# A change to a kernel

A Trainium2 kernel in Tile for eight cores. Each change is traced through the code before it is run; then its result is given, and at the end why.

## The inputs

From the reference program:

~~~python
kernel_name = 'mk_xattn_seq_d1_seqx_r4_6f484b'
~~~

The reference program's inputs, by name, type and shape, before any split over the cores:

~~~text
x: bfloat16 [16, 256, 256]
ctx_1024: bfloat16 [16, 256, 256]
L0_xattn_sa_wq: bfloat16 [256, 256]
L0_xattn_sa_bq: bfloat16 [256]
L0_xattn_sa_wk: bfloat16 [256, 256]
L0_xattn_sa_bk: bfloat16 [256]
L0_xattn_sa_wv: bfloat16 [256, 256]
L0_xattn_sa_bv: bfloat16 [256]
L0_xattn_sa_wo: bfloat16 [256, 256]
L0_xattn_sa_bo: bfloat16 [256]
L0_xattn_ca_wq: bfloat16 [256, 256]
L0_xattn_ca_bq: bfloat16 [256]
L0_xattn_ca_wk: bfloat16 [256, 256]
L0_xattn_ca_bk: bfloat16 [256]
L0_xattn_ca_wv: bfloat16 [256, 256]
L0_xattn_ca_bv: bfloat16 [256]
L0_xattn_ca_wo: bfloat16 [256, 256]
L0_xattn_ca_bo: bfloat16 [256]
L0_xattn_ln1_g: bfloat16 [256]
L0_xattn_ln1_b: bfloat16 [256]
L0_xattn_ln2_g: bfloat16 [256]
L0_xattn_ln2_b: bfloat16 [256]
L0_xattn_ln3_g: bfloat16 [256]
L0_xattn_ln3_b: bfloat16 [256]
L0_xattn_router_w: bfloat16 [256, 8]
L0_xattn_router_b: bfloat16 [8]
L0_xattn_e_w1: bfloat16 [8, 256, 1024]
L0_xattn_e_b1: bfloat16 [8, 1024]
L0_xattn_e_w2: bfloat16 [8, 1024, 256]
L0_xattn_e_b2: bfloat16 [8, 256]
~~~

## The kernel

This version passes the check below. Parts that the changes do not touch are left out, as marked.

~~~python
from concourse import bass, mybir
import concourse.tile as tile
from concourse.libnrt import PhysicalAddress, get_dma_mask_from_physical, logical_to_physical_core_id
from concourse.masks import make_identity
F32 = mybir.dt.float32
BF = mybir.dt.bfloat16
F16 = mybir.dt.float16
I32 = mybir.dt.int32
U32 = mybir.dt.uint32
ACT = mybir.ActivationFunctionType
ALU = mybir.AluOpType
AX = mybir.AxisListType
ET = mybir.EngineType
H, HD, D, FF, E = 16, 16, 256, 1024, 8
SHIFT = 20.0
REC_LO, REC_HI = 1e-30, 1e28
def input_shard_spec():
    c = ("core_a", "core_b", "hbm")
    return {"x": (c, None, None), "ctx_1024": (c, None, None)}
def kernel(tc, ins, outs):
    nc = tc.nc
    P = 128
    NT = 4
    T = NT * P
    NS = 2 * T
    out = outs[0]
    I = lambda n: ins["L0_xattn_" + n]
    import contextlib
    with contextlib.ExitStack() as st:
# ... lines 30 to 33 left out
        ident = cp.tile([P, P], BF, name="ident")
        make_identity(nc, ident[:])
        ones = cp.tile([P, P], BF, name="ones")
        nc.vector.memset(ones[:], 1.0)
        msk = cp.tile([P, 8], F32, name="msk")
# ... lines 39 to 43 left out
        mhalf = cp.tile([P, 2], F32, name="mhalf")
        nc.vector.memset(mhalf[:], -0.5)
        shiftc = cp.tile([P, 1], F32, name="shiftc")
        nc.vector.memset(shiftc[:], -SHIFT)
        e0 = cp.tile([P, P], BF, name="e0")
        nc.vector.memset(e0[:], 0.0)
        nc.vector.memset(e0[0:1, :], 1.0)
        def load_w(name, eng):
            t = cp.tile([P, 2, D], BF, name="w_" + name)
            eng.dma_start(out=t[:], in_=I(name).rearrange("(a p) f -> p a f", p=P))
            return t
        tload = cp.tile([1, 1], F32, name="tload")
        nc.scalar.activation(tload[:], shiftc[0:1, :], ACT.Exp)
        x_sb = cp.tile([P, NT, D], BF, name="in_x")
        c_sb = cp.tile([P, NT, D], BF, name="in_c")
        xv = ins["x"].rearrange("b (i p) d -> p b i d", p=P)
        cv = ins["ctx_1024"].rearrange("b (i p) d -> p b i d", p=P)
        W = {}
        bc = {}
        def load_bc(n, eng, width=D):
            t = cp.tile([P, width], BF, name="bc_" + n)
            eng.dma_start(out=t[:], in_=I(n)[:].partition_broadcast(P))
            bc[n] = t
        cols0 = cp.tile([6, P], BF, name="cols0")
        COLS_A = ("ca_bq", "ln1_g", "ln1_b", "ln2_g", "ln2_b")
        colsA = cp.tile([10, P], BF, name="colsA")
        colsB = cp.tile([64, P], BF, name="colsB")
        def load_col(t, j, n, eng):
            eng.dma_start(out=t[2 * j:2 * j + 2, :], in_=I(n).rearrange("(a p) -> a p", p=P))
# ... lines 73 to 77 left out
        nc.scalar.dma_start(out=x_sb[:, 2:4], in_=xv[:, 1])
        W["sa_wv"] = load_w("sa_wv", nc.sync)
        load_bc("sa_bv", nc.sync)
        nc.sync.dma_start(out=c_sb[:, 0:2], in_=cv[:, 0])
        nc.sync.dma_start(out=c_sb[:, 2:4], in_=cv[:, 1])
# ... lines 83 to 86 left out
        rw = cp.tile([P, 2, E], BF, name="rw")
        b2 = cp.tile([E, D], BF, name="b2")
        W["ca_wq"], W["ca_wo"], W["ca_wv"] = (cp.tile([P, 2, D], BF, name="w_" + n) for n in ("ca_wq", "ca_wo", "ca_wv"))
        for n, w in (("ca_bv", D), ("ca_bo", D), ("ln3_g", D), ("ln3_b", D), ("router_b", E)):
            bc[n] = cp.tile([P, w], BF, name="bc_" + n)
        def load_rest():
            for j, n in enumerate(COLS_A):
                load_col(colsA, j, n, nc.sync)
            for n in ("ca_wq", "ca_wv", "ca_wo"):
                nc.sync.dma_start(out=W[n][:], in_=I(n).rearrange("(a p) f -> p a f", p=P))
                if n == "ca_wv":
                    nc.sync.dma_start(out=bc["ca_bv"][:], in_=I("ca_bv")[:].partition_broadcast(P))
            for n in ("ca_bo", "router_b", "ln3_g", "ln3_b"):
                nc.sync.dma_start(out=bc[n][:], in_=I(n)[:].partition_broadcast(P))
            nc.sync.dma_start(out=rw[:], in_=I("router_w").rearrange("(a p) e -> p a e", p=P))
            nc.sync.dma_start(out=b2[:], in_=I("e_b2")[:, :])
            nc.sync.dma_start(out=colsB[:], in_=I("e_b1").rearrange("e (a p) -> (e a) p", p=P))
        w1 = [cp.tile([P, 2, FF], BF, name=f"w1_{e}") for e in range(E)]
        w2 = [cp.tile([P, 8, D], BF, name=f"w2_{e}") for e in range(E)]
        st.enter_context(tc.manual_schedule(engines={ET.PE, ET.Activation, ET.DVE, ET.Pool}))
        ident16 = cp.tile([P, P], F16, name="ident16")
        tri = cp.tile([P, P], BF, name="tri")
        iota_s = cp.tile([P, T], F16, name="iota_s")
        iota_e = cp.tile([P, E], F32, name="iota_e")
        sid = cp.tile([P, NS // P], F32, name="sid")
        def late_consts():
            nc.gpsimd.tensor_copy(ident16[:], ident[:])
            nc.gpsimd.affine_select(out=tri[:], in_=ones[:], compare_op=ALU.is_gt, fill=0.0,
                                    base=0, pattern=[[1, P]], channel_multiplier=-1)
            nc.gpsimd.iota(iota_s[:], pattern=[[1, T]], base=1, channel_multiplier=0,
                           allow_small_or_imprecise_dtypes=True)
            nc.gpsimd.iota(iota_e[:], pattern=[[1, E]], base=0, channel_multiplier=0,
                           allow_small_or_imprecise_dtypes=True)
            nc.gpsimd.iota(sid[:], pattern=[[P, NS // P]], base=1, channel_multiplier=1,
                           allow_small_or_imprecise_dtypes=True)
            nc.gpsimd.memset(Vc[:, :, :, HD:HD + 1], 1.0)
        cneg = cp.tile([P, 4, P], BF, name="cneg")
# ... lines 124 to 126 left out
        colS = cp.tile([P, 6], F32, name="colS")
        colA = cp.tile([P, 10], F32, name="colA")
        colB = cp.tile([P, 64], F32, name="colB")
        CB = {n: 2 * j for j, n in enumerate(("sa_bq", "sa_bk", "ca_bk") + COLS_A)}
        def col(n, g):
            k = CB[n] + g
            return colS[:, k:k + 1] if k < 6 else colA[:, k - 6:k - 5]
        def cols_T(src, n, dst):
            ps = pa.tile([P, n], BF, name="pcol", tag="M")
            nc.tensor.transpose(ps[:], src, ident[:n, :n])
            nc.vector.tensor_copy(dst, ps[:])
        def pair_T(src, dst, b, act=False):
            ps = pa.tile([P, 2, 2, P], BF, name="tp", tag="M")
            for i in range(2):
                for a in range(2):
                    nc.tensor.transpose(ps[:, a, i, :], src[:, 2 * b + i, a * P:(a + 1) * P], ident[:])
            o = dst[:, :, b * 256:(b + 1) * 256]
            i = ps[:].rearrange("p a i t -> p a (i t)")
            if act:
                nc.scalar.copy(o, i)
            else:
                nc.vector.tensor_copy(o, i)
        def proj_T(wt, srcT, g, tsl, dst, bias, act=False):
            n = tsl.stop - tsl.start
            ps = pa.tile([P, 512], F32, name="pj", tag="M")
            for a in range(2):
                nc.tensor.matmul(ps[:, :n], lhsT=wt[:, a, g * P:(g + 1) * P], rhs=srcT[:, a, tsl],
                                 start=(a == 0), stop=(a == 1))
            if act:
                nc.scalar.activation(dst, ps[:, :n], ACT.Identity, bias=bias)
            else:
                nc.vector.tensor_scalar(out=dst, in0=ps[:, :n], scalar1=bias, scalar2=None, op0=ALU.add)
        def proj_V(wt, srcT, V, bv, b):
            ps = pa.tile([P, 2, D], F32, name="pv", tag="M")
            for i in range(2):
                for a in range(2):
                    nc.tensor.matmul(ps[:, i, :], lhsT=srcT[:, a, (2 * b + i) * P:(2 * b + i + 1) * P],
                                     rhs=wt[:, a, :], start=(a == 0), stop=(a == 1))
            nc.vector.tensor_tensor(out=V[:, 2 * b:2 * b + 2, :, 0:HD],
                                    in0=ps[:].rearrange("p i (h e) -> p i h e", h=H),
                                    in1=bv[:].rearrange("p (h e) -> p h e", h=H).unsqueeze(1).to_broadcast(
                                        [P, 2, H, HD]), op=ALU.add)
        att = contextlib.ExitStack()
        ap_ = att.enter_context(tc.sbuf_pool(name="attn", bufs=1))
        xT = ap_.tile([P, 2, T], BF, name="xT")
        cT = ap_.tile([P, 2, T], BF, name="cT")
        Qs = ap_.tile([P, 2, T], BF, name="Qs")
        Qc = ap_.tile([P, 2, T], BF, name="Qc")
        Kb = [ap_.tile([P, 2, T], BF, name=f"Kb{k}") for k in range(2)]
        Ks32 = ap_.tile([P, H, T // 2], F32, name="Ks")
        Ks = Ks32[:].bitcast(BF)
        Kc32 = ap_.tile([P, H, T // 2], F32, name="Kc")
        Kc = Kc32[:].bitcast(BF)
        Vs = ap_.tile([P, NT, H, HD + 1], BF, name="Vs")
        Vc = ap_.tile([P, NT, H, HD + 1], BF, name="Vc")
        x1T = ap_.tile([P, 2, T], BF, name="x1T")
        recs = cp.tile([P, 2 * NT, H], F32, name="recs")
        x2 = cp.tile([P, NT, D], BF, name="x2")
        x2T = cp.tile([P, 2, T], BF, name="x2T")
        nc.gpsimd.memset(Vs[:, :, :, HD:HD + 1], 1.0)
        for g in range(2):
            nc.gpsimd.memset(Ks32[:, 8 * g + 4:8 * g + 8, 128:256], 0.0)
        nc.gpsimd.memset(Kc32[:], 0.0)
        yst32 = [cp.tile([P, 2, T // 2], F32, name=f"yst{k}") for k in range(3)]
        yst = [t[:].bitcast(BF) for t in yst32]
        def mask_heads(b, heads, eng):
            c = slice(b * 256, b * 256 + 256)
            for h in heads:
                o, i, m = Ks[:, h, c], Kb[0][:, h // 8, c], msk[:, h % 8:h % 8 + 1]
                if eng is nc.vector:
                    eng.tensor_scalar(out=o, in0=i, scalar1=m, scalar2=None, op0=ALU.mult)
                else:
                    eng.tensor_tensor(out=o, in0=i, in1=m.to_broadcast([P, 256]), op=ALU.mult)
        def spread(K, kb, js, c):
            v = K.rearrange("p (g j) t -> p j g t", j=8)
            for j in js:
                r = slice(HD * j, HD * j + HD)
                nc.sync.dma_start(out=v[r, j, :, c], in_=kb[r, :, c])
        def load_experts():
            for e in range(E):
                nc.sync.dma_start(out=w1[e][:], in_=I("e_w1")[e].rearrange("(a p) f -> p a f", p=P))
                nc.sync.dma_start(out=w2[e][:], in_=I("e_w2")[e].rearrange("(a p) d -> p a d", p=P))
        ORDER = (1, 0, 3, 2)
        class Post:
            def __init__(self, i, O, wo, bo, res, g, bb, dstT, tail):
                self.__dict__.update(i=i, O=O, wo=wo, bo=bo, res=res, g=g, bb=bb, dstT=dstT, tail=tail,
                                     ps=None, mv=None)
                rec = recs[:, ORDER.index(i) + (0 if wo is W["sa_wo"] else NT), :]
                nc.vector.reciprocal(rec, O[:, :, HD])
                self.on = wk.tile([P, D], BF, name="on")
                nc.vector.tensor_tensor(out=self.on[:].rearrange("p (h e) -> p h e", h=H), in0=O[:, :, 0:HD],
                                        in1=rec.unsqueeze(2).to_broadcast([P, H, HD]), op=ALU.mult)
            def tr(self):
                self.oT = wk.tile([P, 2, P], BF, name="oT")
                ps = pa.tile([P, 2, P], BF, name="tp", tag="S" if self.tail else "M")
                for a in range(2):
                    nc.tensor.transpose(ps[:, a, :], self.on[:, a * P:(a + 1) * P], ident[:])
                nc.vector.tensor_copy(self.oT[:], ps[:])
            def pre(self):
                if self.ps is None:
                    self.ps = pa.tile([P, D], F32, name="pw", tag="O" if self.tail else "M")[:]
                nc.tensor.matmul(self.ps, lhsT=e0[:], rhs=bc[self.bo][:], start=True, stop=False)
                self.res(self.ps, self.i)
            def wo_(self):
# ... lines 231 to 234 left out
                if self.mv is None:
                    self.mv = wk.tile([P, 2], F32, name="mv", tag="mvt" if self.tail else "mv")
                    self.rstd = wk.tile([P, 1], F32, name="rstd", tag="rst" if self.tail else "rstd")
                stats = wk.tile([P, 6], F32, name="stats")
                if not self.tail:
                    r = wk.tile([P, D], F32, name="r", bufs=3)
# ... lines 241 to 244 left out
                nc.vector.tensor_scalar(out=self.rstd[:], in0=self.mv[:, 1:2], scalar1=1e-5, scalar2=None,
                                        op0=ALU.add)
                nc.gpsimd.tensor_tensor(out=self.rstd[:], in0=self.rstd[:], in1=mhalf[:, 0:1], op=ALU.pow)
            def z_(self):
                self.z = wk.tile([P, D], BF, name="z")
                nc.vector.tensor_scalar(out=self.z[:], in0=self.ps, scalar1=self.mv[:, 0:1],
                                        scalar2=self.rstd[:], op0=ALU.subtract, op1=ALU.mult)
            def trz(self):
                if self.tail:
                    pss = [pa.tile([P, P], BF, name="tz", tag="S")[:] for a in range(2)]
                else:
                    t = pa.tile([P, 2, P], BF, name="tz", tag="M")
                    pss = [t[:, a, :] for a in range(2)]
                for a in range(2):
                    nc.tensor.transpose(pss[a], self.z[:, a * P:(a + 1) * P], ident[:])
                for a in range(2):
                    o = self.dstT[:, a, self.i * P:(self.i + 1) * P]
                    if self.tail and a == 0:
                        nc.scalar.activation(o, pss[a], ACT.Identity, bias=col(self.bb, a), scale=col(self.g, a))
                    else:
                        nc.vector.tensor_scalar(out=o, in0=pss[a], scalar1=col(self.g, a), scalar2=col(self.bb, a),
                                                op0=ALU.mult, op1=ALU.add)
        def res_sa(ps, i):
            nc.tensor.matmul(ps, lhsT=ident[:], rhs=x_sb[:, i, :], start=False, stop=False)
        def res_ca(ps, i):
            for a in range(2):
                nc.tensor.matmul(ps[:, a * P:(a + 1) * P], lhsT=x1T[:, a, i * P:(i + 1) * P], rhs=ident[:],
                                 start=False, stop=False)
        def q_ca(i):
            ps = pa.tile([P, 2, P], F32, name="pq", tag="M")
            for g in range(2):
                for a in range(2):
                    nc.tensor.matmul(ps[:, g, :], lhsT=W["ca_wq"][:, a, g * P:(g + 1) * P],
                                     rhs=x1T[:, a, i * P:(i + 1) * P], start=(a == 0), stop=(a == 1))
            for g in range(2):
                nc.vector.tensor_scalar(out=Qc[:, g, i * P:(i + 1) * P], in0=ps[:, g, :],
                                        scalar1=col("ca_bq", g), scalar2=None, op0=ALU.add)
        def warm(n):
            ps = pa.tile([P, 512], F32, name="warm", tag="S")
            for _ in range(n):
                nc.tensor.matmul(ps[:], lhsT=ident[:], rhs=w1[0][:, 0, 0:512], start=True, stop=True)
        lg = cp.tile([P, NT, E], F32, name="lg")
        mx = cp.tile([P, NT, 8], F32, name="mx")
        ix = cp.tile([P, NT, 8], U32, name="ix")
        def logits(i):
            plg = pa.tile([P, E], F32, name="plg", tag="M")
            for a in range(2):
                nc.tensor.matmul(plg[:], lhsT=x2T[:, a, i * P:(i + 1) * P], rhs=rw[:, a, :],
                                 start=(a == 0), stop=(a == 1))
            nc.vector.tensor_tensor(out=lg[:, i], in0=plg[:], in1=bc["router_b"][:], op=ALU.add)
            nc.vector.max(mx[:, i, :], lg[:, i, :])
            nc.vector.max_index(ix[:, i, :], mx[:, i, :], lg[:, i, :])
        def x2_rows(i, act=False):
            ps = pa.tile([P, 2, P], BF, name="tx", tag="M")
            for a in range(2):
                nc.tensor.transpose(ps[:, a, :], x2T[:, a, i * P:(i + 1) * P], ident[:])
            src = ps[:].rearrange("p a d -> p (a d)")
            if act:
                nc.scalar.copy(x2[:, i, :], src)
            else:
                nc.vector.tensor_copy(x2[:, i, :], src)
        PE_MASK = ()
        units = []
        for Q, K, V, causal in ((Qs, Ks, Vs, True), (Qc, Kc, Vc, False)):
            for i in ORDER:
                kts = (0,) if causal and i % 2 == 0 else (0, 1)
                nh = 8 // len(kts)
                for u in range(H // nh):
                    units.append((Q, K, V, causal, i, kts, range(u * nh, u * nh + nh)))
        NU = len(units)
        pt, Ot = {}, {}
        def scores(n):
            Q, K, V, causal, i, kts, heads = units[n]
            S = pa.tile([P, 1024], F32, name="S", tag="S")
            w = len(heads) * P
            by_pe = causal and i in PE_MASK
            if by_pe:
                for c in range((len(kts) - 1) * w, len(kts) * w, 512):
                    nc.tensor.matmul(S[:, c:c + 512], lhsT=ident[:], rhs=cneg[:].rearrange("p a q -> p (a q)"),
                                     start=True, stop=False, skip_group_check=True)
            for kt in kts:
                for j, h in enumerate(heads):
                    k0 = (i // 2) * 256 + kt * P
                    c = kt * w + j * P
                    nc.tensor.matmul(S[:, c:c + P], lhsT=K[:, h, k0:k0 + P],
                                     rhs=Q[:, h // 8, i * P:(i + 1) * P],
                                     start=not (by_pe and kt == kts[-1]), stop=True, skip_group_check=True)
            p = ap_.tile([P, len(kts), len(heads), P], BF, name="p", tag="p", bufs=6)
            pt[n] = p
            nc.scalar.activation(p[:].rearrange("p k h q -> p (k h q)"), S[:], ACT.Exp, bias=shiftc[:], scale=0.25)
        def causal_mask(n):
            Q, K, V, causal, i, kts, heads = units[n]
            if causal and i not in PE_MASK:
                pm = pt[n][:, len(kts) - 1]
                nc.gpsimd.affine_select(out=pm, in_=pm, compare_op=ALU.is_ge, fill=0.0, base=0,
                                        pattern=[[0, len(heads)], [1, P]], channel_multiplier=-1)
        def av(n):
            Q, K, V, causal, i, kts, heads = units[n]
            if heads[0] == 0:
                Ot[causal, i] = pa.tile([P, H * (HD + 1)], F32, name="o", tag="O")
            O = Ot[causal, i][:].rearrange("p (h e) -> p h e", h=H)
            p = pt.pop(n)
            for j, h in enumerate(heads):
                for kt in kts:
                    nc.tensor.matmul(O[:, h, :], lhsT=p[:, kt, j, :], rhs=V[:, 2 * (i // 2) + kt, h, :],
                                     start=(kt == 0), stop=(kt == kts[-1]))
            return O if heads[-1] == H - 1 else None
        def make_post(causal, i, O, tail=False):
            if causal:
                return Post(i, O, W["sa_wo"], "sa_bo", res_sa, "ln1_g", "ln1_b", x1T, tail)
            return Post(i, O, W["ca_wo"], "ca_bo", res_ca, "ln2_g", "ln2_b", x2T, tail)
        full = slice(0, T)
        b0, b1 = slice(0, 256), slice(256, 512)
        def pre_warm(n):
            t = pa.tile([P, P], F32, name="pw0", tag="S")
            for _ in range(n):
                nc.tensor.matmul(t[:], lhsT=ones[:], rhs=ones[:], start=True, stop=True)
        pre_warm(24)
        pair_T(x_sb, xT, 0)
        cols_T(cols0[0:4], 4, colS[:, 0:4])
        pre_warm(4)
        proj_T(W["sa_wk"], xT, 0, b0, Kb[0][:, 0, b0], col("sa_bk", 0), act=True)
        mask_heads(0, range(0, 4), nc.vector)
        proj_T(W["sa_wq"], xT, 0, b0, Qs[:, 0, b0], col("sa_bq", 0), act=True)
        proj_T(W["sa_wk"], xT, 1, b0, Kb[0][:, 1, b0], col("sa_bk", 1), act=True)
        scores(0)
        mask_heads(0, range(4, 8), nc.vector)
        proj_T(W["sa_wq"], xT, 1, b0, Qs[:, 1, b0], col("sa_bq", 1))
        pair_T(x_sb, xT, 1)
        mask_heads(0, range(8, 12), nc.vector)
        scores(1)
        proj_T(W["sa_wk"], xT, 0, b1, Kb[0][:, 0, b1], col("sa_bk", 0), act=True)
        proj_T(W["sa_wk"], xT, 1, b1, Kb[0][:, 1, b1], col("sa_bk", 1), act=True)
        spread(Ks, Kb[0], range(4, 8), b1)
        load_rest()
        todo = {n: [] for n in range(NU + 8)}
        early = {n: [] for n in range(NU + 8)}
        def at(n, f, *args, **kw):
            todo[n].append(lambda: f(*args, **kw))
        at(0, late_consts)
        at(0, mask_heads, 0, range(12, 16), nc.vector)
        at(1, mask_heads, 1, range(8, 12), nc.gpsimd)
        at(2, mask_heads, 1, range(0, 4), nc.vector)
        at(2, cols_T, cols0[:], 6, colS[:])
        at(1, proj_V, W["sa_wv"], xT, Vs, bc["sa_bv"], 0)
        at(5, cols_T, colsA[:], 10, colA[:])
        at(1, proj_T, W["sa_wq"], xT, 0, b1, Qs[:, 0, b1], col("sa_bq", 0))
        at(2, proj_T, W["sa_wq"], xT, 1, b1, Qs[:, 1, b1], col("sa_bq", 1))
        at(2, pair_T, c_sb, cT, 0)
        at(3, pair_T, c_sb, cT, 1)
        at(3, proj_T, W["ca_wk"], cT, 0, full, Kb[1][:, 0, :], col("ca_bk", 0))
        at(4, proj_T, W["ca_wk"], cT, 1, full, Kb[1][:, 1, :], col("ca_bk", 1))
        at(4, spread, Kc, Kb[1], range(8), full)
        at(4, load_experts)
        at(6, proj_V, W["sa_wv"], xT, Vs, bc["sa_bv"], 1)
        at(8, proj_V, W["ca_wv"], cT, Vc, bc["ca_bv"], 0)
        at(13, proj_V, W["ca_wv"], cT, Vc, bc["ca_bv"], 1)
        for k in range(3):
            at(13 + k, nc.gpsimd.memset, yst32[k][:], 0.0)
        at(20, cols_T, colsB[:], 64, colB[:])
        def schedule_post(n, causal, i, O):
            post = make_post(causal, i, O)
            at(n + 1, post.tr)
            at(n + 2, post.wo_)
            at(n + 4, post.z_)
            if causal:
                at(n + (4 if i == ORDER[0] else 5), post.trz)
                if i == ORDER[0]:
                    early[n + 5].append(lambda: q_ca(i))
                else:
                    at(n + 6, q_ca, i)
            else:
                at(n + 5, post.trz)
                at(n + 6, logits, i)
                at(n + 6, x2_rows, i)
        LAG = 2
        def run_units():
            for n in range(NU):
                for f in early[n]:
                    f()
                if n + 2 < NU:
                    scores(n + 2)
                causal_mask(n)
                if n >= LAG:
                    O = av(n - LAG)
                    if O is not None:
                        schedule_post(n, units[n - LAG][3], units[n - LAG][4], O)
                for f in todo[n]:
                    f()
        ixf = cp.tile([P, 2, NT], F32, name="ixf")
        M12 = cp.tile([P, 2, NT, E], BF, name="M12")
        C12 = cp.tile([P, 2, NT, E], BF, name="C12")
        M = cp.tile([P, NT, E], BF, name="M")
        C = cp.tile([P, NT, E], BF, name="C")
        ex = cp.tile([P, NT, 8], F32, name="ex")
        toti = cp.tile([1, 2, E], I32, name="toti")
        sme = cp.tile([P, NT], F32, name="sme")
        dp = cp.tile([P, NT], F32, name="dp")
        p1 = cp.tile([P, NT, E], F32, name="p1")
        tot = cp.tile([P, E], F32, name="tot")
        ie_b = iota_e[:].unsqueeze(1).unsqueeze(1).to_broadcast([P, 2, NT, E])
        ix_b = ixf[:].unsqueeze(3).to_broadcast([P, 2, NT, E])
        def routing():
            nc.vector.tensor_copy(ixf[:], ix[:, :, 0:2].rearrange("p i k -> p k i"))
            nc.vector.tensor_tensor(out=M12[:], in0=ie_b, in1=ix_b, op=ALU.is_equal)
            nc.vector.tensor_tensor(out=M[:], in0=M12[:, 0], in1=M12[:, 1], op=ALU.add)
            nc.gpsimd.tensor_tensor(out=ex[:], in0=mx[:], in1=mx[:, :, 0:1].to_broadcast([P, NT, 8]),
                                    op=ALU.subtract)
            nc.scalar.activation(ex[:], ex[:], ACT.Exp)
            ptot = pa.tile([P, 2, E], F32, name="ptot", tag="M")
            for i in range(NT):
                nc.tensor.matmul(ptot[:, 0, :], lhsT=ones[:], rhs=M[:, i], start=(i == 0), stop=(i == NT - 1))
            ppos = pa.tile([P, NT, E], F32, name="ppos", tag="M")
            for i in range(NT):
                for j in range(i + 1):
                    nc.tensor.matmul(ppos[:, i, :], lhsT=(tri if j == i else ones)[:], rhs=M[:, j, :],
                                     start=(j == 0), stop=(j == i))
            nc.vector.tensor_tensor(out=C12[:], in0=ie_b, in1=ix_b, op=ALU.is_gt)
            nc.vector.tensor_scalar(out=toti[:, 0, :], in0=ptot[0:1, 0, :], scalar1=1.0, scalar2=float(T),
                                    op0=ALU.max, op1=ALU.min)
            nc.vector.tensor_tensor(out=C[:], in0=C12[:, 0], in1=C12[:, 1], op=ALU.add)
            nc.vector.tensor_reduce(out=sme[:], in_=ex[:], axis=AX.X, op=ALU.add)
            nc.vector.tensor_tensor(out=dp[:], in0=ex[:, :, 1], in1=ex[:, :, 0], op=ALU.subtract)
            nc.vector.scalar_tensor_tensor(out=p1[:], in0=ppos[:], scalar=1.0, in1=M[:],
                                           op0=ALU.add, op1=ALU.mult)
            nc.vector.reciprocal(sme[:], sme[:])
            nc.vector.tensor_tensor(out=dp[:], in0=dp[:], in1=sme[:], op=ALU.mult)
            nc.scalar.activation(dp[:], dp[:], ACT.Exp)
            poff = pa.tile([P, E], F32, name="poff", tag="M")
            for i in range(NT):
                nc.tensor.matmul(poff[:], lhsT=ones[:], rhs=C[:, i], start=(i == 0), stop=(i == NT - 1))
            return poff
        def routing_end(poff):
            nc.vector.tensor_copy(tot[:], poff[:])
            nc.vector.tensor_scalar(out=toti[:, 1, :], in0=poff[0:1, :], scalar1=0.0, scalar2=float(NS),
                                    op0=ALU.max, op1=ALU.min)
            nc.vector.tensor_scalar(out=toti[:, 1, E - 1:E], in0=poff[0:1, E - 1:E], scalar1=float(NS - T),
                                    scalar2=float(NS), op0=ALU.max, op1=ALU.min)
        okt = cp.tile([P, 2 * NT * H], BF, name="okt")
        ok1 = cp.tile([P, 2 * NT * H], BF, name="ok1")
        bad = cp.tile([1, 1], I32, name="bad")
        low = cp.tile([1, 1], F32, name="low")
        def guard(lo, hi):
            r = recs[:, lo:hi, :].rearrange("p i h -> p (i h)")
            o = okt[:, lo * H:hi * H]
            nc.gpsimd.tensor_scalar(out=ok1[:, lo * H:hi * H], in0=r, scalar1=REC_LO, scalar2=None, op0=ALU.is_ge)
            nc.gpsimd.tensor_scalar(out=o, in0=r, scalar1=REC_HI, scalar2=None, op0=ALU.is_le)
            nc.gpsimd.tensor_tensor(out=o, in0=o, in1=ok1[:, lo * H:hi * H], op=ALU.mult)
        def guard_mm():
            pg = pa.tile([1, 2 * NT * H], F32, name="pg", tag="S")
            nc.tensor.matmul(pg[:], lhsT=ones[:, 0:1], rhs=okt[:], start=True, stop=True)
            return pg
        def guard_flag(pg):
            nc.vector.tensor_reduce(out=low[:], in_=pg[:], axis=AX.X, op=ALU.min)
            nc.vector.tensor_scalar(out=bad[:], in0=low[:], scalar1=P - 0.5, scalar2=None, op0=ALU.is_lt)
        def exact():
            cmask = ex_.tile([P, 3 * P], F32, name="cmask")
# ... lines 502 to 504 left out
            for Q, K, V, wo, bo, g_, b_, dstT, causal in (
                    (Qs, Ks, Vs, W["sa_wo"], "sa_bo", "ln1_g", "ln1_b", x1T, True),
                    (Qc, Kc, Vc, W["ca_wo"], "ca_bo", "ln2_g", "ln2_b", x2T, False)):
                with tc.For_i(0, NT, 1) as k:
                    i = (k + ORDER[-1] + 1) % NT
                    q0 = i * P
                    b = i // 2
                    qt = ex_.tile([P, 2, P], BF, name="qt")
                    nc.vector.tensor_copy(qt[:], Q[:, :, bass.ds(q0, P)])
                    on = ex_.tile([P, D], BF, name="on_x")
                    with tc.For_i(0, 8, 1) as j:
                        kj = ex_.tile([P, 2, 2 * P], BF, name="kj")
                        kv = K.rearrange("p (g r) t -> p g (r t)", g=2)
                        nc.vector.tensor_copy(kj[:], kv[:, :, bass.ds(j * T + b * (2 * P), 2 * P)])
                        vj = ex_.tile([P, 2, 2, HD + 1], BF, name="vj")
# ... lines 520 to 524 left out
                        S = pa.tile([P, 2, 2 * P], F32, name="Sx", tag="S")
                        for g in range(2):
                            nc.tensor.matmul(S[:, g, :], lhsT=qt[:, g, :], rhs=kj[:, g, :], start=True, stop=True)
                        sc = ex_.tile([P, 2, 2 * P], F32, name="sc")
                        nc.vector.tensor_scalar(out=sc[:], in0=S[:], scalar1=0.25, scalar2=None, op0=ALU.mult)
                        if causal:
                            for g in range(2):
                                nc.vector.tensor_tensor(out=sc[:, g], in0=sc[:, g],
                                                        in1=cmask[:, bass.ds(P - (i % 2) * P, 2 * P)], op=ALU.add)
                        top = ex_.tile([P, 2], F32, name="top")
# ... lines 535 to 537 left out
                        pb = ex_.tile([P, 2, 2 * P], BF, name="pb")
                        nc.scalar.activation(pb[:], sc[:], ACT.Exp)
                        pT_ = pa.tile([P, 2, 2, P], BF, name="pT", tag="M")
# ... lines 541 to 543 left out
                        pT = ex_.tile([P, 2, 2, P], BF, name="pTs")
                        nc.vector.tensor_copy(pT[:], pT_[:])
                        O = pa.tile([P, 2, HD + 1], F32, name="ox", tag="M")
# ... lines 547 to 550 left out
                        rec = ex_.tile([P, 2], F32, name="rec_x")
# ... lines 552 to 555 left out
                    oT = ex_.tile([P, 2, P], BF, name="oT_x")
                    tp = pa.tile([P, 2, P], BF, name="tp_x", tag="M")
# ... lines 558 to 560 left out
                    ps = pa.tile([P, D], F32, name="pw_x", tag="M")
                    nc.tensor.matmul(ps[:], lhsT=e0[:], rhs=bc[bo][:], start=True, stop=False)
                    if causal:
                        xr = ex_.tile([P, D], BF, name="xr")
                        nc.vector.tensor_copy(xr[:], x_sb[:].rearrange("p i d -> p (i d)")[:, bass.ds(i * D, D)])
                        nc.tensor.matmul(ps[:], lhsT=ident[:], rhs=xr[:], start=False, stop=False)
                    else:
                        x1 = ex_.tile([P, 2, P], BF, name="x1")
                        nc.vector.tensor_copy(x1[:], x1T[:, :, bass.ds(q0, P)])
                        for a in range(2):
                            nc.tensor.matmul(ps[:, a * P:(a + 1) * P], lhsT=x1[:, a, :], rhs=ident[:],
                                             start=False, stop=False)
                    for a in range(2):
                        nc.tensor.matmul(ps[:], lhsT=oT[:, a, :], rhs=wo[:, a, :], start=False, stop=(a == 1))
                    stats = ex_.tile([P, 6], F32, name="stats_x")
                    mv = ex_.tile([P, 2], F32, name="mv_x")
                    rstd = ex_.tile([P, 1], F32, name="rstd_x")
                    nc.vector.bn_stats(stats[:], ps[:])
                    nc.vector.bn_aggr(mv[:], stats[:])
                    nc.vector.tensor_scalar(out=rstd[:], in0=mv[:, 1:2], scalar1=1e-5, scalar2=None, op0=ALU.add)
                    nc.gpsimd.tensor_tensor(out=rstd[:], in0=rstd[:], in1=mhalf[:, 0:1], op=ALU.pow)
                    z = ex_.tile([P, D], BF, name="z_x")
                    nc.vector.tensor_scalar(out=z[:], in0=ps[:], scalar1=mv[:, 0:1], scalar2=rstd[:],
                                            op0=ALU.subtract, op1=ALU.mult)
                    tz = pa.tile([P, 2, P], BF, name="tz_x", tag="M")
                    for a in range(2):
                        nc.tensor.transpose(tz[:, a, :], z[:, a * P:(a + 1) * P], ident[:])
                    y = ex_.tile([P, 2, P], BF, name="y_x")
                    for a in range(2):
                        nc.vector.tensor_scalar(out=y[:, a, :], in0=tz[:, a, :], scalar1=col(g_, a),
                                                scalar2=col(b_, a), op0=ALU.mult, op1=ALU.add)
                    nc.vector.tensor_copy(dstT[:, :, bass.ds(q0, P)], y[:])
                    if causal:
                        pq = pa.tile([P, 2, P], F32, name="pq_x", tag="M")
                        qn = ex_.tile([P, 2, P], BF, name="qn")
                        for g in range(2):
                            for a in range(2):
                                nc.tensor.matmul(pq[:, g, :], lhsT=W["ca_wq"][:, a, g * P:(g + 1) * P],
                                                 rhs=y[:, a, :], start=(a == 0), stop=(a == 1))
                            nc.vector.tensor_scalar(out=qn[:, g, :], in0=pq[:, g, :], scalar1=col("ca_bq", g),
                                                    scalar2=None, op0=ALU.add)
                        nc.vector.tensor_copy(Qc[:, :, bass.ds(q0, P)], qn[:])
                    else:
                        plg = pa.tile([P, E], F32, name="plg_x", tag="M")
                        for a in range(2):
                            nc.tensor.matmul(plg[:], lhsT=y[:, a, :], rhs=rw[:, a, :], start=(a == 0),
                                             stop=(a == 1))
                        lgx = ex_.tile([P, E], F32, name="lgx")
                        mxx = ex_.tile([P, 8], F32, name="mxx")
                        ixx = ex_.tile([P, 8], U32, name="ixx")
                        nc.vector.tensor_tensor(out=lgx[:], in0=plg[:], in1=bc["router_b"][:], op=ALU.add)
                        nc.vector.max(mxx[:], lgx[:])
                        nc.vector.max_index(ixx[:], mxx[:], lgx[:])
                        nc.vector.tensor_copy(mx[:].rearrange("p i k -> p (i k)")[:, bass.ds(i * 8, 8)], mxx[:])
                        nc.vector.tensor_copy(ix[:].rearrange("p i k -> p (i k)")[:, bass.ds(i * 8, 8)], ixx[:])
                        px = pa.tile([P, 2, P], BF, name="px_x", tag="M")
                        for a in range(2):
                            nc.tensor.transpose(px[:, a, :], y[:, a, :], ident[:])
                        nc.vector.tensor_copy(x2[:].rearrange("p i d -> p (i d)")[:, bass.ds(i * D, D)],
                                              px[:].rearrange("p a d -> p (a d)"))
            nc.vector.tensor_copy(last.on[:], on[:])
            last.tr()
            last.wo_()
        why = "flags, counts and offsets are clamped on the vector engine before the load"
        at(NU - 1, guard, 0, 2 * NT - 1)
        run_units()
        av(NU - 2)
        O = av(NU - 1)
        last = make_post(False, ORDER[-1], O, tail=True)
        guard(2 * NT - 1, 2 * NT)
        for f in todo[NU]:
            f()
        last.tr()
        pg = guard_mm()
        guard_flag(pg)
        last.wo_()
        for n in range(NU + 1, NU + 8):
            for f in todo[n]:
                f()
        redo = nc.values_load(bad[0:1, 0:1], min_val=0, max_val=1, skip_runtime_bounds_check_because=why)
        with tc.sbuf_pool(name="exact", bufs=1) as ex_:
            with tc.If(redo != 0, preferred_fallthrough_block=False):
                exact()
        warm(2)
        last.z_()
        last.trz()
        logits(ORDER[-1])
        x2_rows(ORDER[-1], act=True)
        warm(2)
        poff = routing()
        routing_end(poff)
        warm(3)
        att.close()
        rt = st.enter_context(tc.sbuf_pool(name="route", bufs=1, reuse_waits="tile"))
        def regs(eng, row):
            _, vals = nc.values_load_multi_w_load_instructions(
                toti[0:1, row, :], engines=[eng], min_val=0 if row else 1, max_val=NS if row else T,
                skip_runtime_bounds_check_because=why)
            return vals
        cnt_pe = regs(ET.PE, 0)
        cnt_act = regs(ET.Activation, 0)
        cnt_dve = regs(ET.DVE, 0)
        shp = {}
        def shape_regs(e):
            r = nc.tensor.shape_register(e)
            nc.tensor.move_shape([r], [[(1, cnt_pe[e])]])
            a = nc.scalar.shape_register(e)
            nc.scalar.move_shape([a], [[(1, cnt_act[e])]])
            v = nc.vector.shape_register(e)
            nc.vector.move_shape([v], [[(1, cnt_dve[e])]])
            shp[e] = (r, a, v)
        NST = NS // P
        yT = rt.tile([P, 2, NS + T], BF, name="yT")
        sel, pd, xg, hT, py = {}, {}, {}, {}, {}
        def open_pp():
            aps.close()
            return st.enter_context(tc.psum_pool(name="psm", bufs=2, reuse_waits="tile"))
        def make_sel(e):
            v = shp[e][2]
            sel[e] = wk.tile([P, NT, T], BF, name="sel", tag="sel", bufs=2)
            for i in range(NT):
                nc.vector.tensor_scalar(out=sel[e][:, i, :].shape_from_register(v),
                                        in0=iota_s[:].shape_from_register(v),
                                        scalar1=p1[:, i, e:e + 1], scalar2=None, op0=ALU.is_equal)
        def disp_mm(e, a, i):
            r = shp[e][0]
            if i == 0:
                pd[e, a] = pp.tile([P, 512], F32, name=f"pd{a}", tag=f"D{a}", bufs=1)
            nc.tensor.matmul(pd[e, a][:].shape_from_register(r), lhsT=x2[:, i, a * P:(a + 1) * P],
                             rhs=sel[e][:, i, :].shape_from_register(r), start=(i == 0), stop=(i == NT - 1))
        def disp_cp(e, a):
            v = shp[e][2]
            xg[e, a] = wk.tile([P, T], BF, name=f"xg{a}", tag=f"xg{a}", bufs=2)
            nc.vector.tensor_copy(xg[e, a][:].shape_from_register(v), pd[e, a][:].shape_from_register(v))
        def l1(e, ft):
            r, a_, _ = shp[e]
            if ft == 0:
                hT[e] = wk.tile([P, 8, T], BF, name="hT", tag="hT", bufs=2)
            ps = pp.tile([P, 512], F32, name="ph", tag="M", bufs=4)
            for a in range(2):
                nc.tensor.matmul(ps[:, :].shape_from_register(r), lhsT=w1[e][:, a, ft * P:(ft + 1) * P],
                                 rhs=xg[e, a][:].shape_from_register(r), start=(a == 0), stop=(a == 1))
            nc.scalar.activation(hT[e][:, ft, :].shape_from_register(a_), ps[:, :].shape_from_register(a_),
                                 ACT.Gelu, bias=colB[:, e * 8 + ft:e * 8 + ft + 1])
        def l2(e, ft):
            r = shp[e][0]
            if ft == 0:
                py[e] = pp.tile([P, 2, 512], F32, name="py", tag="S", bufs=1)
            for a in range(2):
                nc.tensor.matmul(py[e][:, a, :].shape_from_register(r), lhsT=w2[e][:, ft, a * P:(a + 1) * P],
                                 rhs=hT[e][:, ft, :].shape_from_register(r), start=(ft == 0), stop=(ft == 7))
        def y_out(e):
            a_ = shp[e][1]
            for a in range(2):
                nc.scalar.activation(yst[e % 3][:, a, :].shape_from_register(a_),
                                     py[e][:, a, :].shape_from_register(a_), ACT.Copy)
        def y_place(e):
            nc.vector.tensor_copy(yT[:, :, bass.ds(off_last if e == E - 1 else off_dve[e], T)], yst[e % 3])
        Comb = rt.tile([P, NST, T], BF, name="Comb")
        def comb_parts(s, eng):
            c0 = rt.tile([P, 2, T], BF, name="c0", tag="c0" if eng is nc.vector else "c1", bufs=2)
            yield eng.tensor_scalar(out=c0[:], in0=srow[:], scalar1=sid[:, s:s + 1], scalar2=None, op0=ALU.is_equal)
            yield eng.tensor_tensor(out=c0[:], in0=c0[:], in1=wrow[:], op=ALU.mult)
            yield eng.tensor_tensor(out=Comb[:, s, :], in0=c0[:, 0], in1=c0[:, 1], op=ALU.add)
        def row(src, idn, dst, k):
            ps = pp.tile([P, 512], F32, name="prow", tag="M", bufs=4)
            for i in range(NT):
                nc.tensor.matmul(ps[:, i * P:(i + 1) * P], lhsT=src[:, k, i:i + 1].to_broadcast([P, P]),
                                 rhs=idn[:], start=True, stop=True)
            nc.vector.tensor_copy(dst[:, k, :], ps[:])
# ... lines 731 to 744 left out
        wts = rt.tile([P, 2, NT], F32, name="wts")
        wd2 = rt.tile([P, 2, NT, E], F32, name="wd2")
        wd = rt.tile([P, NT, E], BF, name="wd")
        sm = rt.tile([P, 2, NT, E], F32, name="sm")
        slot = rt.tile([P, 2, NT], F32, name="slot")
        wts16 = rt.tile([P, 2, NT], BF, name="wts16")
        slot16 = rt.tile([P, 2, NT], F16, name="slot16")
        srow = rt.tile([P, 2, T], F16, name="srow")
        wrow = rt.tile([P, 2, T], BF, name="wrow")
        wdT = rt.tile([E, NT, P], BF, name="wdT")
        p2 = rt.tile([P, NT, E], F32, name="p2")
        def prep():
            nc.vector.tensor_scalar(out=wts[:, 0], in0=dp[:], scalar1=1.0, scalar2=None, op0=ALU.add)
            nc.vector.reciprocal(wts[:, 0], wts[:, 0])
            nc.vector.tensor_tensor(out=wts[:, 1], in0=dp[:], in1=wts[:, 0], op=ALU.mult)
            nc.vector.tensor_copy(wts16[:], wts[:])
            nc.gpsimd.tensor_tensor(out=p2[:], in0=p1[:], in1=tot[:].unsqueeze(1).to_broadcast([P, NT, E]),
                                    op=ALU.add)
            nc.gpsimd.tensor_tensor(out=sm[:], in0=M12[:], in1=p2[:].unsqueeze(1).to_broadcast([P, 2, NT, E]),
                                    op=ALU.mult)
            nc.gpsimd.tensor_tensor(out=wd2[:], in0=M12[:], in1=wts[:].unsqueeze(3).to_broadcast([P, 2, NT, E]),
                                    op=ALU.mult)
            nc.gpsimd.tensor_tensor(out=wd[:], in0=wd2[:, 0], in1=wd2[:, 1], op=ALU.add)
        def prep2():
            nc.vector.tensor_reduce(out=slot[:], in_=sm[:], axis=AX.X, op=ALU.add)
            nc.vector.tensor_copy(slot16[:], slot[:])
        def prep_wd():
            pwt = pp.tile([E, NT, P], BF, name="pwt", tag="M", bufs=4)
            for i in range(NT):
                nc.tensor.transpose(pwt[:, i, :], wd[:, i, :], ident[:])
            nc.vector.tensor_copy(wdT[:], pwt[:])
        ysb = rt.tile([P, NST, D], BF, name="ysb")
        pc = {}
        def y_rows(s):
            ps = pp.tile([P, 2, P], BF, name="pyt", tag=f"D{s % 2}", bufs=1)
            for a in range(2):
                nc.tensor.transpose(ps[:, a, :], yT[:, a, s * P:(s + 1) * P], ident[:])
            psv = ps[:].rearrange("p a d -> p (a d)")
            if s % 2:
                nc.vector.tensor_copy(ysb[:, s, :], psv)
            else:
                nc.scalar.copy(ysb[:, s, :], psv)
        def combine_head(i):
            pc[i] = pp.tile([P, 512], F32, name="pc", tag="M", bufs=4)[:, :D]
            nc.tensor.matmul(pc[i], lhsT=ident[:], rhs=x2[:, i, :], start=True, stop=False)
            nc.tensor.matmul(pc[i], lhsT=wdT[:, i, :], rhs=b2[:], start=False, stop=False)
        def combine(i, tiles):
            for s in tiles:
                nc.tensor.matmul(pc[i], lhsT=Comb[:, s, i * P:(i + 1) * P], rhs=ysb[:, s, :],
                                 start=False, stop=(s == NST - 1))
# ... lines 795 to 799 left out
        for e in range(E + 1):
            for ft in range(8):
                if e + 1 < E and ft < 4:
                    for k in (2 * ft, 2 * ft + 1):
                        disp_mm(e + 1, k // 4, k % 4)
# ... lines 805 to 808 left out
                if e >= 1:
                    for g in L2_AT.get(ft, ()):
                        l2(e - 1, g)
                if e >= 2 and combs and ft == 3:
                    cur = comb_parts(combs.pop(0), nc.vector)
                    next(cur)
                if ft == 4 and e + 2 < E:
                    make_sel(e + 2)
                if ft in (5, 6) and e >= 2:
                    next(cur, None)
                if ft == 5 and e == 0:
                    prep()
                if ft == 7 and e == 0:
                    prep2()
                if e == 1 and ft in (1, 3):
                    row(slot16, ident16, srow, ft // 2)
                if e == 1 and ft in (5, 7):
                    row(wts16, ident, wrow, (ft - 5) // 2)
                if e >= 2 and ft in (1, 5):
                    next(pool_c, None)
                if ft == 6 and e == 2:
                    prep_wd()
                if e == E and ft < NT:
                    combine_head(ft)
                if e == E and ft >= 4:
                    y_rows(ft - 4)
            if e >= 1:
# ... lines 836 to 846 left out
        mine = [rt.tile([P, D], BF, name=f"mine{i}") for i in range(NT)]
        every = [rt.tile([P, 8, D], BF, name=f"every{i}") for i in range(NT)]
        ov = out.rearrange("(r b) (i p) d -> p r (b i) d", r=8, p=P)
        def send_tile(cc, k):
            for arm in tc.SwitchCoreId([ET.Pool, ET.SP]):
                rank = arm.logical % 8
                def phys(r):
                    return logical_to_physical_core_id(arm.logical - rank + r, arm.node_id_4, trn_type="TRN2")
                if rank == 0:
                    inc = sum(bin(get_dma_mask_from_physical(phys(r), arm.pa.phys)).count("1") for r in range(1, 8))
# ... lines 857 to 859 left out
                    nc.sync.dma_start(out=ov[:, 1:8, k, :], in_=every[k][:, 1:8, :])
                else:
                    to = phys(0)
                    pa = PhysicalAddress.from_phys(to, node_id=arm.node_id_4)
                    cc.remote_dma(every[k][:, rank, :], mine[k][:], remote_sem=cc.sems[k], pid=pa.pnc,
                                  routing_id=pa.rid, dma_engine_mask=get_dma_mask_from_physical(arm.pa.phys, to))
        with tc.collective(replica_groups=[list(range(8))], shared_outs=[t[:] for t in every], sems=NT) as cc:
            mv3, rs3, tmp3 = {}, {}, {}
            for i in range(NT + 1):
                k = i - 1
                if i < NT:
                    ps = pc[i]
                    combine(i, range(half, NST))
                    st3 = wk.tile([P, 6], F32, name="st3")
                    nc.vector.bn_stats(st3[:], ps)
                    mv3[i] = wk.tile([P, 2], F32, name="mv3")
                    rs3[i] = wk.tile([P, 1], F32, name="rs3")
                    tmp3[i] = rt.tile([P, D], F32, name="tmp3", bufs=2)
                if k >= 0:
                    nc.vector.scalar_tensor_tensor(out=mine[k][:], in0=tmp3[k][:], scalar=rs3[k][:],
                                                   in1=bc["ln3_b"][:], op0=ALU.mult, op1=ALU.add)
                if i < NT:
                    nc.vector.bn_aggr(mv3[i][:], st3[:])
# ... lines 883 to 885 left out
                    nc.vector.scalar_tensor_tensor(out=tmp3[i][:], in0=pc[i], scalar=mv3[i][:, 0:1],
                                                   in1=bc["ln3_g"][:], op0=ALU.subtract, op1=ALU.mult)
                if k >= 0:
                    send_tile(cc, k)
~~~

## The check

Each version is built for the chip and then run in the instruction-level simulator with its race detector on. The run must end, and the outputs must be finite and agree with the reference within bounds. A version can fail by a data race, a semaphore race, a deadlock, NaN or inf, wrong values, a read of memory that it has not written, or a refusal by the build. The simulator fills memory that was never written with NaN and refuses most reads of bytes that still belong to an earlier tile. Tile gives a tile its slot at its first write; tiles of one tag take their slots in the order in which the code first writes them, while other ready work may be reordered; a deadlock over slots is found when the kernel is built.

## Change 1, to the kernel above

~~~diff
--- before.py
+++ after.py
@@ -303,7 +303,7 @@
                 nc.scalar.copy(x2[:, i, :], src)
             else:
                 nc.vector.tensor_copy(x2[:, i, :], src)
-        PE_MASK = ()
+        PE_MASK = (1,)
         units = []
         for Q, K, V, causal in ((Qs, Ks, Vs, True), (Qc, Kc, Vc, False)):
             for i in ORDER:
@@ -404,31 +404,36 @@
         at(20, cols_T, colsB[:], 64, colB[:])
         def schedule_post(n, causal, i, O):
             post = make_post(causal, i, O)
+            if causal and i == ORDER[0]:
+                at(n + 1, post.tr)
+                at(n + 2, post.wo_)
+                at(n + 4, post.z_)
+                at(n + 5, post.trz)
+                early[n + 6].append(lambda: q_ca(i))
+                return
+            last_but_one = not causal and i == ORDER[2]
             at(n + 1, post.tr)
             at(n + 2, post.wo_)
-            at(n + 4, post.z_)
+            at(n + (3 if last_but_one else 4), post.z_)
+            at(n + (4 if last_but_one else 5), post.trz)
             if causal:
-                at(n + (4 if i == ORDER[0] else 5), post.trz)
-                if i == ORDER[0]:
-                    early[n + 5].append(lambda: q_ca(i))
-                else:
-                    at(n + 6, q_ca, i)
+                at(n + 6, q_ca, i)
             else:
-                at(n + 5, post.trz)
-                at(n + 6, logits, i)
-                at(n + 6, x2_rows, i)
-        LAG = 2
+                at(n + (5 if last_but_one else 6), logits, i)
+                at(n + (5 if last_but_one else 6), x2_rows, i)
         def run_units():
+            nxt = 0
             for n in range(NU):
                 for f in early[n]:
                     f()
                 if n + 2 < NU:
                     scores(n + 2)
                 causal_mask(n)
-                if n >= LAG:
-                    O = av(n - LAG)
+                while nxt <= n - (2 if units[nxt][3] and units[nxt][4] not in PE_MASK else 1):
+                    O = av(nxt)
                     if O is not None:
-                        schedule_post(n, units[n - LAG][3], units[n - LAG][4], O)
+                        schedule_post(n, units[nxt][3], units[nxt][4], O)
+                    nxt += 1
                 for f in todo[n]:
                     f()
         ixf = cp.tile([P, 2, NT], F32, name="ixf")
@@ -624,7 +629,6 @@
         why = "flags, counts and offsets are clamped on the vector engine before the load"
         at(NU - 1, guard, 0, 2 * NT - 1)
         run_units()
-        av(NU - 2)
         O = av(NU - 1)
         last = make_post(False, ORDER[-1], O, tail=True)
         guard(2 * NT - 1, 2 * NT)
~~~

### Trace

1. Hunks in order.
- `PE_MASK = (1,)`: causal units of `i == 1` get their diagonal mask from a matmul of `cneg` into tile `S`, and `causal_mask` skips them.
- `schedule_post`: moves `trz` and `q_ca` for the first post, and `z_`, `trz`, `logits`, `x2_rows` for cross `i == ORDER[2]`; touches `todo`, `early` and the PSUM tags used there.
- `run_units`: the fixed `LAG = 2` becomes a `while` over `nxt` with lag 2 or 1. This changes when `av` reads `p`, `Vs`, `Vc` and first writes tag `O`.
- The tail loses `av(NU - 2)`.

2. Unit list. Causal i=1 has `kts` (0,1) and nh=4: units 0-3. i=0 has `kts` (0,) and nh=8: units 4-5. i=3: 6-9. i=2: 10-11. Cross units come in fours: i=1 12-15, i=0 16-19, i=3 20-23, i=2 24-27. NU=28.

3. First hunk: does the mask matmul accumulate correctly? For unit 0, w = 4*128 = 512. `range((len(kts) - 1) * w, len(kts) * w, 512)` gives only c=512, so `S[:, 512:1024]` takes `ident` times `cneg` (512 bf16 columns) with `start=True`. `S` has 1024 fp32, two 2 KiB banks, so this is exactly the second bank. For kt=0, `start=not (by_pe and kt == kts[-1])` is True; those starts clear bits only in the first bank. For kt=1, start is False and the four products land on columns whose bits the mask matmul set, so they add. The Trainium skill's PSUM page says that a start clears bits over the output's own bank only and that a later matmul without it adds where the bit is set. The structure holds.

4. Who writes `cneg`? It is allocated with `cneg = cp.tile([P, 4, P], BF, name="cneg")`, and the lines right after it are left out. Its contents cannot be judged; no guess is made. Both operands are bf16 in SBUF, 512 columns, a legal matmul.

5. `run_units`, the new order of `av`, by hand. Within one trip the order is `early[n]`, `scores(n + 2)`, `causal_mask(n)`, the `while`, then `todo[n]`.
- n=0: unit 0 is causal with i=1 in `PE_MASK`, so lag 1; 0 <= -1 is false.
- n=1: 0 <= 0 holds, so `av(0)` runs; then 1 <= 0 is false.
- n=2: `av(1)`; n=3: `av(2)`; n=4: `av(3)` and `schedule_post(4, True, 1)`.
- n=5: unit 4 has lag 2; 4 <= 3 is false. n=6: `av(4)`; n=7: `av(5)`, post of i=0.
- n=11: `av(9)`, post of i=3. n=13: `av(11)`, post of i=2, then unit 12 has lag 1, so `av(12)` in the same trip.
- n=16, 20, 24: posts of cross 1, 0, 3. n=27: `av(26)`.
Every unit through 26 runs once, and `O = av(NU - 1)` takes 27. Dropping `av(NU - 2)` is therefore consistent.

6. Does every moved `av` find its V? `av(0)` has i=1, so its matmuls read `rhs=V[:, 2 * (i // 2) + kt, h, :]` = `Vs[:, 0, h, :]` and `Vs[:, 1, h, :]` for h 0..3, all 17 columns. The writers of `Vs` are:
- `nc.gpsimd.memset(Vs[:, :, :, HD:HD + 1], 1.0)`, which writes column 16 only;
- `proj_V`, which writes `V[:, 2 * b:2 * b + 2, :, 0:HD]`.
The b=0 call is `at(1, proj_V, W["sa_wv"], xT, Vs, bc["sa_bv"], 0)`, so it sits in `todo[1]`. The `for f in todo[n]` loop stands after the `while` in trip 1. So `av(0)` is emitted before `proj_V` for b=0. With the former lag of two, `av(0)` came in trip 2, after `todo[1]`.

7. Could anything turn that order round? The dependency tracker works from emission order: a read emitted before a write gets a write-after-read edge, so `proj_V`'s DVE write waits for `av(0)`. It cannot become a read after the write. PE is also in `manual_schedule(engines={ET.PE, ...})`. Nothing in trip 0 writes V: `todo[0]` holds `late_consts`, which touches `Vc`'s column only, and `mask_heads`, which writes `Ks`. `early[1]` is empty. Before the loop only `proj_T`, `pair_T`, `mask_heads`, `scores`, `spread` and loads are called. The left-out lines between `Vs`'s allocation and the loop are in `Post.wo_`, and no `Post` exists before trip 4. So columns 0:16 of `Vs` tiles 0 and 1 are never written when `av(0)` reads them. This is certain on every run.

8. Consequence. Those 16 columns are fresh NaN fill, and the tile already owns its bytes through the memset, so no slot wait hides it. Were the read let through, NaN would pass into `O[:, 0:4, 0:16]`; the denominator column stays finite, and `on` for rows of tile 1 would carry NaN into x1.

9. The other V reads: `av(1)` at n=2 follows `todo[1]`. `av(6)` at n=8 follows `Vs` b=1 in `todo[6]`. `av(12)` at n=13 follows `Vc` b=0 in `todo[8]`. `av(20)` at n=21 follows `Vc` b=1 in `todo[13]`. Only unit 0 is too early.

10. Posts against their readers. Post of i=1 at n=4: `tr` 5, `wo_` 6, `z_` 8, `trz` 9, `q_ca` in `early[10]`, ahead of `scores(12)`, which trip 10 issues. `colA` comes from `todo[5]`, before `trz` in 9. i=0: `q_ca` in 13 against `scores(16)` in trip 14. i=3: 17 against 18. i=2: 19 against 22. `todo[5]` is filled at trip 4, before it is drained. All in time.

11. Cross i=3, post at 24: `tr` 25, `wo_` 26, `z_` 27, `trz` in `todo[28]`, `logits` and `x2_rows` in 29. `todo[NU]` and the loop over NU+1..NU+7 drain them. `guard(0, 7)` in `todo[27]` reads `recs` rows written by trip 24.

12. Slots of tag `O` in trip 13: `make_post` emits its DVE reads of the old `O` before `av(12)` first writes the next, so the order has no cycle there. The depth of that tag is on a left-out line. `p` has 6 buffers, and earlier consumption only frees them sooner.

13. Weighing: the unseen `cneg` contents are only possible trouble. The read of `Vs` by `av(0)` in trip 1, ahead of its only writer in `todo[1]`, follows from printed lines and is met almost at once. The forecast is a failure by reading memory never written; NaN downstream is the nearest alternative label.

Verdict before the run: it reads memory that it has not written, or goes out of bounds (chance of passing: 3 in 100).

### Result

The version read memory that it had not written, or went out of bounds.

~~~text
concourse.bass_interp.WorkerFailure: Worker process crashed during simulation: 1 (exit code 1), 2 (exit code 1), 3 (exit code 1), 4 (exit code 1), 5 (exit code 1), 6 (exit code 1), 7 (exit code 1), 8 (exit code 1)
Worker 1 raised RuntimeError: Attempt to read data for sbuf tensor Vs_201 (id: 68) accessed memory that's partially uninitialized
(The other workers' errors are in this exception's `raised`, and on stderr.)
~~~

## Trying a fix

Step 6 found this fault: the uninitialized part of `Vs_201` is columns 0:16 of tiles 0 and 1, read by `av(0)` in trip 1. The batch-0 `proj_V` must precede that call; queueing it in `todo[0]` supplies this and keeps the shorter lag.

~~~diff
--- before.py
+++ after.py
@@ -387,5 +387,5 @@
         at(2, mask_heads, 1, range(0, 4), nc.vector)
         at(2, cols_T, cols0[:], 6, colS[:])
-        at(1, proj_V, W["sa_wv"], xT, Vs, bc["sa_bv"], 0)
+        at(0, proj_V, W["sa_wv"], xT, Vs, bc["sa_bv"], 0)
         at(5, cols_T, colsA[:], 10, colA[:])
         at(1, proj_T, W["sa_wq"], xT, 0, b1, Qs[:, 0, b1], col("sa_bq", 0))
~~~

`todo[0]` drains before trip 1, so `av(0)` gains a true dependence on the V write. The weight, bias and `xT` writes all come earlier, and the one `M` tile is released by its own add. The other V reads are in time. Unseen are the contents of `cneg` and the depths of the pools; a wrong mask value or a slot shortage could still show. Both seem unlikely, so passing is expected. Chance of passing: 88 in 100.

The patched version passed the check.

The run bears out the order: with the block-0 `proj_V` in `todo[0]`, every read of `Vs` finds written values. This cures the fault and keeps the shorter lag and the mask by matmul. It gives up only the former place of that projection, one trip later. By the order of emission, keeping lag 2 for unit 0 alone would also put `av(0)` after the projection; that version was not run. The doubts over `cneg` and the pool depths did not show in the simulator; the patched version was not run on a chip.

## Why change 1 failed

The deciding rule comes from the code: within a trip, `run_units` runs the `while` with `av(nxt)` before `for f in todo[n]`, so a producer queued for the same trip is emitted after its reader. Before the change, `LAG = 2` put `av(0)` one trip later and so protected the `at(1, proj_V, ...)` line.

A chip would be harmed (not run): by the code, the matmuls would take leftover SBUF bytes as V.

The trace in hindsight. The forecast was right. Steps 6 and 7 decided it. Recounting the units (28), the trips of `av`, the `w` of 512 and the post schedule finds these right. One sentence of step 7 is false as written: its list of what "only" is called before the loop leaves out `pre_warm` and `cols_T`. Neither writes V, so the conclusion stands.

The result settles step 7's order and step 8's partly written tile; the NaN path of step 8 was not reached. Step 4 left the contents of `cneg` open, and step 12 the unseen depth of tag `O`. Both doubts are answered in the simulator by the patched version, which changes neither. The run of the patched version showed no second fault; the failing run stopped at the first.

To carry over. When a change shortens the lag at which a software-pipelined consumer is emitted, recompute the trip of each of its calls and check that each producer queued by trip number is emitted before the first call that reads its output, including the order of calls within one trip.
